# A change to a kernel

A Trainium2 kernel in raw Bass. Each change is traced through the code before it is run; then its result is given, and at the end why.

## The inputs

From the reference program:

~~~python
kernel_name = 'mk_gnn_preln_d4_gnn_r16_dd09b7'
~~~

The reference program's inputs, by name, type and shape:

~~~text
x: float32 [6250, 128]
src: int32 [106250]
dst: int32 [106250]
edge_type_500: int32 [106250]
L0_gnn_rel_emb: float32 [500, 128]
L0_gnn_W_neighbor: float32 [128, 128]
L0_gnn_loop_weight: float32 [128, 128]
L1_gnn_W_in: float32 [128, 256]
L1_gnn_b_in: float32 [256]
L1_gnn_router_W: float32 [3, 512, 8]
L1_gnn_router_b: float32 [3, 8]
L1_gnn_weak_W: float32 [3, 4, 256, 256]
L1_gnn_weak_b: float32 [3, 4, 256]
L1_gnn_strong_W1: float32 [3, 4, 256, 512]
L1_gnn_strong_b1: float32 [3, 4, 512]
L1_gnn_strong_W2: float32 [3, 4, 512, 256]
L1_gnn_strong_b2: float32 [3, 4, 256]
L1_gnn_conf_W: float32 [3, 256, 1]
L1_gnn_conf_b: float32 [3, 1]
L1_gnn_W_out: float32 [256, 128]
L1_gnn_b_out: float32 [128]
L2_gnn_W1: float32 [128, 128]
L2_gnn_b1: float32 [128]
L2_gnn_W2: float32 [128, 1]
L2_gnn_b2: float32 [1]
L2_gnn_W4: float32 [128, 128]
L2_gnn_b4: float32 [128]
L3_gnn_Wl: float32 [3, 128, 128]
L3_gnn_bl: float32 [3, 128]
L3_gnn_Wr: float32 [3, 128, 128]
~~~

## The kernel

This version passes the check below. Parts that the changes do not touch are left out, as marked.

~~~python
import concourse.bass as bass
from concourse import mybir
from contextlib import ExitStack, contextmanager
N = 6250
E = 106250
D = 128
H = 256
RELS = 500
NE = 8
NW = 4
P = 128
GROUP = 4
WIN = 64
RING = 16
HALF = RING // 2
GROUPS = RING // GROUP
TILES = -(-E // P)
TURNS = -(-TILES // RING)
PERIOD = (4, 4, 4, 5)
PERIODS = 11
STEP_GROUPS = (6,) + PERIOD * PERIODS + (4, 4, 4, 3)
STEPS = len(STEP_GROUPS)
FIRST_GROUP = [sum(STEP_GROUPS[:i]) for i in range(STEPS + 1)]
# ... lines 24 to 54 left out
FP = mybir.dt.float32
F16 = mybir.dt.float16
B16 = mybir.dt.bfloat16
PARTS = 3
LAST_GROUP = TURNS * GROUPS - 1
YH = 2 * D
# ... lines 61 to 65 left out
AX = mybir.AxisListType
# ... lines 67 to 82 left out
        self.eng, self.sem, self.n = eng, sem, 0
# ... lines 84 to 89 left out
        self.sem, self.names = sem, names.split()
# ... lines 91 to 98 left out
    def done(self, name, ins, wait=False):
        assert self.mine.names[self.next] == name, (self.mine.names[self.next], name)
        self.next += 1
        ins.then_inc(self.mine.sem, 1)
        if wait:
            self.need(self.mine, name)
# ... lines 105 to 110 left out
def gnn_kernel(nc, t, out):
    ctx = ExitStack()
    with ctx:
        def sb(name, shape, dt=FP):
            return ctx.enter_context(nc.sbuf_tensor(name, shape, dt))
        def dram(name, shape, dt=FP):
            return nc.dram_tensor(name, shape, dt, kind="Internal").ap()
        bank = [ctx.enter_context(nc.semaphore(f"signal{k}")) for k in range(32)]
        gathered = [ctx.enter_context(nc.semaphore(f"gathered{k}")) for k in range(RING)]
# ... lines 120 to 122 left out
        def sbuf(name, shape, dt=FP):
            uses[0] += 1
            return nc.sbuf_tensor(f"{name}_{uses[0]}", shape, dt)
# ... lines 126 to 156 left out
        ident = sb("ident", [P, P])
# ... lines 158 to 169 left out
        def setup():
            with ExitStack() as tmp:
# ... lines 172 to 197 left out
                with phase(nc, bank, "zeroed", "loaded", "filled", "pool_own", "consts", "own_s", "masked",
# ... lines 199 to 202 left out
                    def _(sp):
# ... lines 204 to 206 left out
                        sp.dma_start(irow[1][:, cols:TCOLS], vecs[1][E - ROW:E].rearrange("(o j) -> o j", o=1)
                                     .to_broadcast((P, ROW))).then_inc(filled, 16)
# ... lines 209 to 234 left out
                    def _(pool):
                        nc.gpsimd.memset(irow[0][:, cols:TCOLS], 0)
                        nc.gpsimd.memset(irow[2][:, cols:TCOLS], 0).then_inc(zeroed, 1)
                        nc.gpsimd.memset(ident[:, :], 0.0).then_inc(pool_own, 1)
# ... lines 239 to 248 left out
                        nc.gpsimd.affine_select(out=ident[:, :], in_=ident[:, :], compare_op=ALU.not_equal, fill=1.0,
# ... lines 250 to 258 left out
                    def _(dve):
# ... lines 260 to 265 left out
                        own(nc.vector.tensor_reduce(least, v, AX.X, ALU.min))
                        own(nc.vector.tensor_reduce(most, v, AX.X, ALU.max))
                        own(nc.vector.tensor_tensor(v, v, least.unsqueeze(2).to_broadcast([P, SETS, ROW]), ALU.subtract))
                        own(nc.vector.tensor_tensor(most, most, least, ALU.subtract))
                        own(nc.vector.tensor_reduce(span, most, AX.X, ALU.max))
# ... lines 271 to 277 left out
                        own(nc.vector.tensor_reduce(morer, ip[0:1, 7, 0:P], AX.X, ALU.max))
# ... lines 279 to 287 left out
                        for r in range(len(PERIOD)):
                            some = basef[:, FIRST_GROUP[1]:FIRST_GROUP[steps_of.stop]].rearrange("o (a g) -> o a g", g=span_of)
                            at = FIRST_GROUP[1 + r] - FIRST_GROUP[1]
                            own(nc.vector.tensor_reduce(minr[:, steps_of].rearrange("o (a r) -> o a r", r=len(PERIOD))[:, :, r],
                                                        some[:, :, at:at + PERIOD[r]], AX.X, ALU.min))
                        for i in (0, *range(steps_of.stop, STEPS)):
                            own(nc.vector.tensor_reduce(minr[:, i:i + 1], basef[:, FIRST_GROUP[i]:FIRST_GROUP[i + 1]], AX.X, ALU.min))
# ... lines 295 to 297 left out
                        own(nc.vector.scalar_tensor_tensor(out=touch, in0=ip[0:NB, 0, 0:STEPS], scalar=end_col[0:NB, :],
                                                           in1=iota_row0[0:NB, 0:STEPS], op0=ALU.is_le, op1=ALU.mult))
                        own(nc.vector.tensor_reduce(last_col, touch, AX.X, ALU.max))
                        nc.vector.tensor_tensor(last_col, last_col, iota_col0[0:NB, :], ALU.subtract).then_inc(asked, 1)
                        own(nc.vector.tensor_scalar(mayber, mayber, float(2 * STEPS), 1.0, ALU.mult, ALU.add))
# ... lines 303 to 309 left out
                        own(nc.vector.tensor_reduce(tailr, in_steps, AX.X, ALU.add))
                        nc.vector.tensor_copy(tail_start[0:1, :], tailr)
                        dve.wait_ge(spread, 3)
                        own(nc.vector.scalar_tensor_tensor(out=hit, in0=ip[0:STEPS, 2, 0:NB], scalar=step_no, in1=spare_less,
                                                           op0=ALU.is_equal, op1=ALU.mult))
                        nc.vector.tensor_reduce(block_col, hit, AX.X, ALU.add).then_inc(asked, 1)
# ... lines 316 to 318 left out
                    def _(pe):
# ... lines 320 to 322 left out
                        for k in range(3):
                            for a in range(SETS):
                                for q in range(GROUP):
                                    c = a * ROW + q * P
                                    nc.tensor.transpose(ip[:, SETS * k + a, q * P:(q + 1) * P], frow[k][:, c:c + P],
                                                        ident[:, :])
                        nc.tensor.transpose(ip[0:SETS, 6, 0:P], least, ident[:, :])
                        nc.tensor.transpose(ip[0:1, 7, 0:P], span, ident[:, :]).then_inc(transposed, 1)
# ... lines 331 to 333 left out
                        nc.tensor.transpose(ip[0:1, 1, 0:NB], last_col, ident[0:NB, 0:NB]).then_inc(spread, 1)
# ... lines 335 to 337 left out
                        nc.tensor.transpose(ip[0:1, 3, 0:STEPS], block_col, ident[0:STEPS, 0:STEPS]).then_inc(spread, 1)
# ... lines 339 to 357 left out
        def edge_pass(table, width, work, edge_net=None, prologue=None):
            n_sums = 2
            rounds = nc.values_load(more[0:1, 0:1], min_val=0, max_val=NPAD // WIN) + 1
            with ExitStack() as tmp:
                ring = tmp.enter_context(sbuf("ring", [P, RING, YH + 1], FP) if edge_net
                                         else sbuf("ring", [P, RING, PARTS * width], B16))
                onehot = tmp.enter_context(sbuf("onehot", [P, 2, HALF, WIN], FP if edge_net else B16))
                sums = tmp.enter_context(psum("sums", [P, 2, 512]))
                bufs = work.buffers(tmp)
                names = ["onehot_ready", "tiles_done", "added", "finished", "block_in", "late_in", "block_out",
                         "pe_result", "act_result", "dve_result", "pe_late", "act_late", "dve_late",
# ... lines 369 to 385 stand in the diff
                    tiles_done, added, finished = sem["tiles_done"], sem["added"], sem["finished"]
                    onehot_ready = sem["onehot_ready"]
                    work.bind(sem, bufs, loop == "edges")
                    def over(eng, per_tile, per_tile_last=None, flush=None):
                        def step(i, works):
                            due = [[w, 0] for w in works]
                            first, n = FIRST_GROUP[i] * GROUP, STEP_GROUPS[i] * GROUP
                            for j in range(n):
                                turn, k = divmod(first + j, RING)
# ... lines 395 to 398 left out
                            for w, _ in due:
                                assert next(w, None) is None, "all of a block's work has its place in the step"
# ... lines 401 to 404 left out
                        if loop == "edges":
# ... lines 406 to 429 left out
                            if flush:
                                flush()
# ... lines 432 to 444 left out
                    def _(pool):
                        if loop != "edges":
                            return
                        for i in turns(pool, 0, TURNS):
                            for k in range(RING):
                                pool.wait_ge(tiles_done, i * RING + (k + 1))
                                pool.nop(nofuse=True)
                                nc.gpsimd.indirect_dma_start(
                                    ring[:, k, 0:YH] if edge_net else ring[:, k, :], None, table,
                                    bass.IndirectOffsetOnAxis(ap=src_idx[:, i * RING + k:i * RING + k + 1].bitcast(U32), axis=0),
                                ).then_inc(gathered[k], 16)
                    @block.scalar
                    def _(act):
# ... lines 458 to 460 left out
                        def load_targets(i, h):
                            act.dma_start(relb[:, h, :].rearrange("p (g j) -> p g j", j=ROW),
                                          rel_rows[bass.ds(i * GROUPS + h * 2, 2), :].unsqueeze(0).to_broadcast((WIN, 2, ROW))
                                          ).then_inc(sem[f"rel_loaded{h}"], 16)
                        def load_window(i, g):
                            w = act.value_load(win[0:1, bass.ds(i * GROUPS + g, 1)], min_val=0, max_val=SPARE)
                            act.wait_ge(tiles_done, i * RING + GROUP * (g + 1))
                            act.dma_start(ywin[:, g, :], parts_yb[bass.ds(w, WIN), :]).then_inc(sem[f"ywin_loaded{g}"], 16)
                        def copy_sums(n):
                            act.wait_ge(tiles_done, RING + GROUP * (n + 1))
# ... lines 471 to 477 stand in the diff
                                    load_rel(i + 1, g // 2)
                                load_window(i + (g + 2) // GROUPS, (g + 2) % GROUPS)
# ... lines 480 to 493 stand in the diff
                                act.wait_ge(sem[f"ywin_loaded{k}"], TURNS * 16 + 16)
                    @block.sync
                    def _(sp):
                        if prologue and loop == "edges":
                            prologue(sp, sem["small_loaded"], sem["large_loaded"], sem["down_loaded"])
                        over(sp, lambda i, k: None)
                    @block.vector
                    def _(dve):
                        if loop == "blocks" and not edge_net:
                            first_round()
                        def one_hots(i, h):
                            dve.wait_ge(tiles_done, i * RING + HALF * (h + 1))
                            cols = rel[:, bass.ds(i * RING + h * HALF, HALF)].unsqueeze(2).to_broadcast([P, HALF, WIN])
                            places = iota_row[:, :].unsqueeze(1).to_broadcast([P, HALF, WIN])
                            if edge_net:
                                dve.wait_ge(sem[f"rel_loaded{h}"], i * 16 + 16)
# ... lines 510 to 530 stand in the diff
                                dve.wait_ge(tiles_done, i * RING + GROUP * (g + 3))
                                j = g * GROUP % HALF
                                nc.vector.tensor_tensor(onehot_w[:, g % 2, :, :], onehot[:, g // 2, j:j + GROUP, :],
                                                        weight[:, g % 2, :].unsqueeze(2).to_broadcast([P, GROUP, WIN]),
                                                        ALU.mult).then_inc(sem["weighted"], 1)
                            if q == 0 and g % 2 == 0:
# ... lines 537 to 544 stand in the diff
                                return
                            w = dve.value_load(win[0:1, bass.ds(i * GROUPS + g, 1)], min_val=0, max_val=SPARE)
                            dve.wait_ge(tiles_done, i * RING + (GROUP * (g + 1) + RING))
                            dve.wait_ge(added, i * GROUPS + (g + 2))
                            nc.vector.tensor_tensor(
                                acc[:, 0:n_sums, bass.ds(w, WIN)], acc[:, 0:n_sums, bass.ds(w, WIN)],
                                sums[:, g % 2, 0:n_sums * WIN].rearrange("p (a j) -> p a j", j=WIN),
                                ALU.add).then_inc(added, 1)
                        def add_sums(n):
                            w = dve.value_load(win[0:1, bass.ds(n, 1)], min_val=0, max_val=SPARE)
                            dve.wait_ge(sem["turned"], n + 1)
                            dve.wait_ge(added, n + 2)
                            nc.vector.tensor_tensor(acc[0:1, 1, bass.ds(w, WIN)], acc[0:1, 1, bass.ds(w, WIN)],
                                                    sums[0:1, n % 2, WIN:2 * WIN], ALU.add)
                            nc.vector.tensor_tensor(acc[:, 0, bass.ds(w, WIN)], acc[:, 0, bass.ds(w, WIN)],
                                                    sums[:, n % 2, 0:WIN], ALU.add).then_inc(added, 1)
                        if loop == "edges":
                            dve.sem_inc(added, 2)
                            one_hots(0, 0)
# ... lines 564 to 571 stand in the diff
                    def _(pe):
                        def tile_sum(ap, lhs, rhs, first, last=False):
                            return nc.tensor.matmul(ap, lhs, rhs, start=first, stop=last, skip_group_check=True)
                        def hidden_net(i, k):
# ... lines 576 to 589 stand in the diff
                            nc.tensor.transpose(sums[:, n % 2, 0:WIN], held_sums[:, n % 2, 0:D], ident[0:WIN, 0:WIN])
                            nc.tensor.matmul(sums[0:1, n % 2, WIN:2 * WIN], held_sums[:, n % 2, D:D + 1], ident[0:WIN, 0:WIN],
                                             start=True, stop=True).then_inc(sem["turned"], 1)
                        def net_tile(i, k, ahead=True):
                            g, q = divmod(k, GROUP)
                            if k + GROUP < RING:
                                hidden_net(i, k + GROUP)
# ... lines 597 to 602 stand in the diff
                                return
                            if n >= 2:
                                pe.wait_ge(sem["copied"], n - 1)
                            pe.wait_ge(sem["weighted"], n + 1)
                            for j in range(GROUP):
                                last = nc.tensor.matmul(by_target[:, g % 2, 0:D + 1], onehot_w[:, g % 2, j, :],
                                                        ring[:, g * GROUP + j, D:YH + 1], start=(j == 0), stop=(j == GROUP - 1))
                            last.then_inc(tiles_done, GROUP)
                        def tile(i, k):
                            g, q = divmod(k, GROUP)
                            if k % HALF == 0:
                                pe.wait_ge(onehot_ready, i * 2 + (k // HALF + 1))
                            if q == 0:
                                pe.wait_ge(added, i * GROUPS + (g + 1))
                            burst = width == H
                            if burst and q < GROUP - 1:
                                return
                            for j in range(k - q if burst else k, k + 1):
                                pe.wait_ge(gathered[j], i * 16 + 16)
                                hot = onehot[:, g // 2, j % HALF, :]
                                for a in range(width // D):
                                    for c in range(PARTS):
                                        lo = c * width + a * D
                                        last = tile_sum(sums[:, g % 2, a * WIN:(a + 1) * WIN], ring[:, j, lo:lo + D],
                                                        hot, j % GROUP == 0 and a == 0 and c == 0, j % GROUP == GROUP - 1)
                            if q == GROUP - 1:
                                last.then_inc(tiles_done, GROUP)
                        if loop == "edges":
                            pe.sem_inc(tiles_done, RING)
                            if edge_net:
                                for k in range(GROUP):
                                    hidden_net(0, k)
                        if edge_net:
                            over(pe, net_tile, lambda i, k: net_tile(i, k, ahead=False), lambda: turn_sums(LAST_GROUP))
                        else:
                            over(pe, tile)
                with nc.Fori(0, rounds):
                    with phase(nc, bank, *names, pool_dmas=gathered) as (block, sems):
                        programs(block, sems, "edges")
                    next_round()
                with phase(nc, bank, *names) as (block, sems):
                    programs(block, sems, "blocks")
        class Work:
# ... lines 646 to 704 left out
            def cut_dve(self, m, x, left, cut):
                m.done("cut0", nc.vector.tensor_copy(cut[0], x), wait=True)
                m.done("left", nc.vector.tensor_tensor(left, x, cut[0], ALU.subtract), wait=True)
                m.done("cut1", nc.vector.tensor_copy(cut[1], left), wait=True)
                m.done("cut2", nc.vector.tensor_tensor(cut[2], left, cut[1], ALU.subtract))
            NORM_DVE = "stats meanvar var_eps rstd shift"
            NORM_ACT = "norm_root h_row"
            def norm_dve(self, m, x, s, at):
# ... lines 713 to 719 left out
                m.done("shift", nc.vector.scalar_tensor_tensor(out=s[:, 11:12], in0=s[:, 6:7], scalar=-1.0,
                                                               in1=s[:, 10:11], op0=ALU.mult, op1=ALU.mult))
            def norm_act(self, m, x, s, h, at):
# ... lines 723 to 726 left out
                m.done("h_row", nc.scalar.activation(h, x, ACT.Relu, bias=s[:, 11:12], scale=s[:, 10:11]))
        def rows_of(table, b, lo=0, hi=None):
            return table[bass.ds(b * P, P), lo:(hi or table.shape[1])]
# ... lines 730 to 821 left out
        class Layer1(Work):
# ... lines 823 to 898 left out
            def mix(self, m, name, out, expert, e, so_far):
                m.done(name, nc.vector.scalar_tensor_tensor(out=out, in0=expert, scalar=self.b[0]["gate"][:, e:e + 1],
                                                            in1=so_far, op0=ALU.mult, op1=ALU.add), wait=True)
            def on_dve(self, dve, m, i, b, added):
# ... lines 903 to 935 left out
                m.done("gate0", nc.vector.tensor_tensor(col[:, 6:7], col[:, 4:5], col[:, 5:6], ALU.mult), wait=True)
                m.done("gate1", nc.vector.tensor_tensor(col[:, 7:8], col[:, 6:7], s["ecol"][:, 0:1], ALU.mult), wait=True)
                m.done("pick0", nc.vector.tensor_scalar(s["g1"][:, :], iota_row0[:, 0:NE], s["topf"][:, 0:1], col[:, 6:7],
                                                        ALU.is_equal, ALU.mult))
                m.done("pick1", nc.vector.tensor_scalar(s["g2"][:, :], iota_row0[:, 0:NE], s["topf"][:, 1:2], col[:, 7:8],
                                                        ALU.is_equal, ALU.mult), wait=True)
# ... lines 942 to 1032 left out
            def late_pe(self, pe, m, i, b, routed):
# ... lines 1034 to 1047 left out
                for a in range(2):
                    ins = nc.tensor.transpose(p["misc"][:, a * P:(a + 1) * P], s["row"][:, a * P:(a + 1) * P], ident[:, :])
# ... lines 1050 to 1052 left out
                for k in range(2):
                    ins = nc.tensor.matmul(p["misc"][:, 0:D], s["ht2"][:, k, :], self.last["w_out"][:, k, :],
# ... lines 1055 to 1058 left out
                m.done("h2_t", nc.tensor.transpose(p["misc"][:, 0:P], s["hn"][:, :], ident[:, :]))
                yield 14
                m.need(self.act2, "h2_t_sb")
                m.done("h2_w", nc.tensor.matmul(p["misc"][:, 0:D], s["hnt"][:, :], self.last["w1"], start=True, stop=True))
            def late_sp(self, sp, m, i, b):
                s, _ = self.b
                n = 3 if self.last else 2
                if self.last:
# ... lines 1067 to 1073 left out
                    self.stored(m, [(rows_of(parts_yb, b), s["cut"][:, :]), (rows_of(rows_yh, b), s["yh"][:, :])])
# ... lines 1075 to 1087 left out
            def late_act(self, act, m, i, b):
# ... lines 1089 to 1093 left out
                m.done("row_t_sb", nc.scalar.copy(s["ht2"][:, :, :], p["misc"][:, 0:H].rearrange("p (a j) -> p a j", j=P)))
# ... lines 1095 to 1099 left out
                m.done("h_row", nc.scalar.activation(s["hn"][:, :], s["x"][:, :], ACT.Relu, bias=s["st"][:, 11:12],
# ... lines 1101 to 1103 left out
                m.done("h2_t_sb", nc.scalar.copy(s["hnt"][:, :], p["misc"][:, 0:P]))
            def late_dve(self, dve, m, i, b):
# ... lines 1106 to 1118 left out
                m.done("x_part", nc.vector.tensor_tensor(s["u"][:, :], p["misc"][:, 0:D], self.last["b_out"], ALU.add), wait=True)
# ... lines 1120 to 1126 left out
                yield 8
                m.need(self.act2, "norm_root")
                m.done("rstd", nc.vector.reciprocal(st[:, 10:11], st[:, 9:10]), wait=True)
                m.done("shift", nc.vector.scalar_tensor_tensor(out=st[:, 11:12], in0=st[:, 6:7], scalar=-1.0,
                                                               in1=st[:, 10:11], op0=ALU.mult, op1=ALU.mult))
# ... lines 1132 to 1138 stand in the diff
        class Layer2(Work):
            BEGIN = 4
            PE = "agg_t w_col h_t h_w4"
            ACT = "sums_in cleared norm_root h_row"
            DVE = "w_sb h_t_sb part0 part1 part2 new_x " + Work.NORM_DVE + Work.CUT
            def __init__(self, w4, b4):
                self.w4, self.b4 = w4, b4
# ... lines 1146 to 1174 left out
            def on_dve(self, dve, m, i, b, added):
# ... lines 1176 to 1183 left out
                m.done("part0", nc.vector.scalar_tensor_tensor(out=s["u"][:, :], in0=s["h"][:, :], scalar=s["col"][:, :],
                                                               in1=p["pb"][:, 0:P], op0=ALU.mult, op1=ALU.subtract))
                yield 12
                m.need(self.pe, "h_w4")
                m.done("part1", nc.vector.tensor_tensor(s["v"][:, :], p["pa"][:, P:P + D], self.b4, ALU.add), wait=True)
                m.done("part2", nc.vector.scalar_tensor_tensor(out=s["v"][:, :], in0=s["v"][:, :],
                                                               scalar=node_deg[:, bass.ds(b, 1)], in1=s["u"][:, :],
                                                               op0=ALU.mult, op1=ALU.add), wait=True)
# ... lines 1192 to 1196 left out
            def on_pe(self, pe, m, i, b, added):
# ... lines 1198 to 1200 left out
                m.done("agg_t", nc.tensor.transpose(p["pb"][:, 0:P], s["agg"][:, :], ident[:, :]))
                m.done("w_col", nc.tensor.matmul(p["pb"][:, P:P + 1], s["wsum"][0:1, :], ones[0:1, 0:1], start=True, stop=True))
                self.loaded(m, 2)
                m.done("h_t", nc.tensor.transpose(p["pa"][:, 0:P], s["h"][:, :], ident[:, :]))
                yield 11
                m.need(self.dve, "h_t_sb")
                m.done("h_w4", nc.tensor.matmul(p["pa"][:, P:P + D], s["ht"][:, :], self.w4, start=True, stop=True))
        def edge_codes(block_base, column_of, places, begin, wn, wl, w_in, b_in, embp):
            stage = acc[:, :, :].rearrange("p a n -> p (a n)")
            assert 3 * TCOLS <= NB * D
            src_i, dst_i, type_i = (stage[:, k * TCOLS:(k + 1) * TCOLS].bitcast(I32) for k in range(3))
            fine = TCOLS // FINE
            with ExitStack() as tmp:
                def part(name, shape, dt=FP):
                    return tmp.enter_context(sbuf(name, shape, dt))
# ... lines 1216 to 1231 left out
                with phase(nc, bank, "own_s", "consts", "shifted", "masked", "compared", "counted", "coded", "spilled",
# ... lines 1233 to 1255 left out
                    def _(dve):
                        own = Chain(dve, own_s)
                        def low(field, value):
                            own(nc.vector.tensor_scalar(int1[:, :], value, P - 1, None, ALU.bitwise_and))
                            own(nc.vector.tensor_copy(code16[:, :, 2 * field:2 * field + 4],
                                                      int1[:, :].unsqueeze(2).to_broadcast([P, TCOLS, 4])))
# ... lines 1262 to 1272 left out
                        own(nc.vector.scalar_tensor_tensor(out=f0[:, :], in0=f2, scalar=float(NODE_BLOCKS), in1=f0[:, :],
                                                           op0=ALU.mult, op1=ALU.add))
                        own(nc.vector.scalar_tensor_tensor(out=f1, in0=f1, scalar=float(TINY), in1=f2,
                                                           op0=ALU.mult, op1=ALU.add))
# ... lines 1277 to 1280 left out
                        nc.vector.tensor_tensor(small.rearrange("p g (b t) -> p g b t", t=2),
                                                gmax2[:, :, :].unsqueeze(2).to_broadcast([P, fine, TINY_BLOCKS // 2, 2]),
                                                blocks[:, :].rearrange("p (b t) -> p b t", t=2).unsqueeze(1)
                                                .to_broadcast([P, fine, TINY_BLOCKS // 2, 2]), ALU.is_lt).then_inc(compared, 1)
                        nc.vector.scalar_tensor_tensor(out=code[:, :, 4], in0=db[:, :], scalar=float(TYPE_COLS),
                                                       in1=f1, op0=ALU.mult, op1=ALU.add)
                        nc.vector.scalar_tensor_tensor(out=code[:, :, 5], in0=db[:, :], scalar=float(NODE_BLOCKS * TINY),
                                                       in1=f0[:, :], op0=ALU.mult, op1=ALU.add).then_inc(coded, 1)
# ... lines 1289 to 1347 left out
        def first_layer(block_base, column_of, places, begin, embp, wn, wl, w_in, b_in):
# ... lines 1349 to 1358 left out
            with ExitStack() as tmp:
# ... lines 1360 to 1398 left out
                with phase(nc, bank, *names) as (block, sems):
# ... lines 1400 to 1409 left out
                    first, second, remained, third, stored = (sem[n] for n in ("first", "second", "remained", "third", "stored"))
# ... lines 1411 to 1507 left out
                    def _(dve):
                        def window(w):
                            b, n = divmod(w, BATCH)
                            r = b % HELD
                            if n == 0:
                                dve.wait_ge(sem[f"edges{r}"], (b // HELD + 1) * (16 * BATCH))
                                base = block_base[:, b * BATCH:(b + 1) * BATCH, :]
                                nc.vector.tensor_tensor(held[:, r, :, :, 4:6], held[:, r, :, :, 4:6],
                                                        base.unsqueeze(2).to_broadcast([P, BATCH, LANES, 2]),
                                                        ALU.subtract).then_inc(localised, 1)
                                nc.vector.tensor_copy(pairs_of[:, b % 2, :, 0:8], held16[:, r, :, 0:8])
                                dve.wait_ge(localised, 2 * b + 1)
                                nc.vector.tensor_copy(pairs_of[:, b % 2, :, 8:10], held[:, r, :, :, 4].rearrange("p n l -> p (n l)")
                                                      .unsqueeze(2).to_broadcast([P, BATCH * LANES, 2])).then_inc(localised, 1)
# ... lines 1522 to 1533 left out
                        def layer(h):
# ... lines 1535 to 1552 left out
                            m.done("scaled", nc.vector.tensor_tensor(
                                u[:, 0:nb, :], even_ps[:, 0:nb * D].rearrange("p (b d) -> p b d", d=D),
                                norm.unsqueeze(2).to_broadcast([P, nb, D]), ALU.mult), wait=True)
# ... lines 1556 to 1596 left out
                        def norm():
# ... lines 1598 to 1615 left out
                            nc.vector.tensor_scalar(mean, mean, -0.5, None, ALU.mult).then_inc(var_s, 1)
# ... lines 1617 to 1619 left out
                            nc.vector.tensor_tensor(shift, mean, rstd, ALU.mult).then_inc(scaled, 1)
                            for q in range(parts):
                                yield 12 + 3 * q
                                dve.wait_ge(first, q + 1)
                                nc.vector.tensor_tensor(r_nodes[:, chunk(q), :], h_nodes[:, chunk(q), :], parts_in[:, chunk(q), 0, :],
                                                        ALU.subtract).then_inc(remained, 1)
                                yield 14 + 3 * q
                                dve.wait_ge(second, q + 1)
                                nc.vector.tensor_tensor(parts_in[:, chunk(q), 2, :], r_nodes[:, chunk(q), :],
                                                        parts_in[:, chunk(q), 1, :], ALU.subtract).then_inc(third, 1)
                        def sum_of_counts():
                            dve.wait_ge(evicted, halves * windows)
                            nc.vector.tensor_reduce(total[:, :], tally[:, :], AX.X, ALU.add).then_inc(sem["summed"], 1)
# ... lines 1633 to 1765 left out
                    def _(act):
# ... lines 1767 to 1827 left out
                        def norm():
# ... lines 1829 to 1833 left out
                            for q in range(parts):
# ... lines 1835 to 1840 left out
                                nc.scalar.copy(parts_in[:, chunk(q), 0, :], h_nodes[:, chunk(q), :]).then_inc(first, 1)
# ... lines 1842 to 1859 left out
        def far_sums(table, tmp, relations=None):
            ring = tmp.enter_context(sbuf("far_ring", [P, GROUP, PARTS * D], B16))
# ... lines 1862 to 1867 left out
            with ExitStack() as own:
                sums = own.enter_context(psum("far_ps", [P, 512]))
                rounds = nc.values_load(far[0:1, 0:1], min_val=1, max_val=NPAD // WIN + 1)
                with nc.Fori(0, rounds):
                    with phase(nc, bank, "idx_ready", "hot_ready", "summed", "added", pool_dmas=gathered) as (block, sems):
# ... lines 1873 to 1885 left out
                        def _(pool):
                            with pool.Fori(0, steps(pool)) as i:
                                pool.wait_ge(idx_ready, i + 1)
                                for k in range(GROUP):
# ... lines 1890 to 1893 left out
                                    ).then_inc(gathered[k], 16)
                                    if relations is not None:
# ... lines 1896 to 1899 left out
                                        ).then_inc(gathered[GROUP + k], 16)
# ... lines 1901 to 1915 left out
                        def _(pe):
                            with pe.Fori(0, steps(pe)) as i:
                                pe.wait_ge(hot_ready, i + 1)
                                for k in range(GROUP):
                                    pe.wait_ge(gathered[k], i * 16 + 16)
                                    if relations is not None:
                                        pe.wait_ge(gathered[GROUP + k], i * 16 + 16)
# ... lines 1923 to 1933 left out
        def blocks_again(work):
            with ExitStack() as tmp:
                bufs = work.buffers(tmp)
                names = ["added", "finished", "block_in", "block_out", "pe_result", "act_result", "dve_result"]
                with phase(nc, bank, *names) as (block, sems):
                    work.bind(dict(zip(names, sems)), bufs, False)
                    def over(eng):
                        start = eng.value_load(far[0:1, 2:3], min_val=0, max_val=SPARE_BLOCK)
                        work.credits(eng)
                        with eng.Fori(0, SPARE_BLOCK + 1 - start) as i:
                            b = nc.s_assert_within(start + i, 0, SPARE_BLOCK,
                                                   skip_runtime_bounds_check_because="i ends at SPARE_BLOCK")
                            for _ in work.part(eng, i, b, None):
                                pass
# ... lines 1948 to 1959 left out
        def dense_pass(l, w3, bufs):
# ... lines 1961 to 1971 left out
            with ExitStack() as tmp:
                ps = tmp.enter_context(psum("agg_ps", [P, 2, 512]))
                xt_ps, xw_ps, aw_ps, sq_ps = (tmp.enter_context(psum(n, [P, 512])) for n in ("xt_ps", "xw_ps", "aw_ps", "sq_ps"))
                with phase(nc, bank, *names) as (block, sems):
# ... lines 1976 to 2090 left out
                    def _(dve):
# ... lines 2092 to 2094 left out
                        for g in range(halves + 1):
                            h = g - 1
                            if g:
# ... lines 2098 to 2131 left out
                                else:
                                    own(nc.vector.tensor_scalar(rows[:, blk, :], u[:, 0:nb, :], 0.0, None, ALU.max))
                                    own(nc.vector.tensor_copy(nxt[:, blk, 0, :], rows[:, blk, :]))
                                    own(nc.vector.tensor_tensor(left[:, 0:nb, :], rows[:, blk, :], nxt[:, blk, 0, :],
                                                                ALU.subtract))
                                    own(nc.vector.tensor_copy(nxt[:, blk, 1, :], left[:, 0:nb, :]))
                                    nc.vector.tensor_tensor(nxt[:, blk, 2, :], left[:, 0:nb, :], nxt[:, blk, 1, :],
                                                            ALU.subtract).then_inc(sem["row_done"], 1)
                            if g < halves:
# ... lines 2141 to 2143 left out
                                nc.vector.scalar_tensor_tensor(out=agg[:, at:at + HALF_COLS], in0=ps[:, g % 2, 0:HALF_COLS],
                                                               scalar=counts_hold[:, :], in1=acc[:, 0, node:node + HALF_COLS],
                                                               op0=ALU.mult, op1=ALU.add).then_inc(sem["agg_in"], 1)
# ... lines 2147 to 2171 left out
        def expert_tables(lay, pairs):
# ... lines 2173 to 2184 left out
            with phase(nc, bank, "loaded") as (block, (loaded,)):
# ... lines 2186 to 2194 left out
                def _(dve):
                    nc.vector.tensor_copy(w["ident16"], ident[:, :])
                    first_round()
            return w
        def load_experts(l, w):
            def prologue(sp, small, large, down):
# ... lines 2201 to 2210 left out
                go(w["weak_b"][:, :, :].rearrange("p e f -> p (e f)"), bcast_vec(t["L1_gnn_weak_b"][l, :, :].rearrange("e f -> (e f)")))
                go(w["down_b"][:, :, :].rearrange("p e f -> p (e f)"), bcast_vec(t["L1_gnn_strong_b2"][l, :, :].rearrange("e f -> (e f)")))
                go(w["router_b"][:, 0:NE], bcast_vec(t["L1_gnn_router_b"][l, :]))
                go(w["router_b"][:, NE:NE + 1], bcast_vec(t["L1_gnn_conf_b"][l, :]))
# ... lines 2215 to 2221 left out
                assert (count[small], count[large], count[down]) == (w["small"], w["large"], w["down"]), count
            return prologue
        def layer3_weights(lay, nrm):
            w3 = [lay.enter_context(sbuf("w3", [P, 3, D])) for _ in range(3)]
            with ExitStack() as tmp:
                raw = tmp.enter_context(sbuf("raw", [P, 3, 2, D]))
                pt = tmp.enter_context(psum("pt", [P, 3, 512]))
                with phase(nc, bank, "loaded", "done", "stored") as (block, (loaded, done, stored)):
# ... lines 2230 to 2233 left out
                    def _(sp):
                        sp.dma_start(parts128[1][SPARE:NPAD, :], parts128[0][SPARE:NPAD, :]).then_inc(stored, 16)
                        for l in range(3):
                            sp.dma_start(raw[:, l, 0, :], t["L3_gnn_Wl"][l, :, :]).then_inc(loaded, 16)
                            sp.dma_start(raw[:, l, 1, :], t["L3_gnn_Wr"][l, :, :]).then_inc(loaded, 16)
                            sp.dma_start(w3[l][:, 2, :], bcast_vec(t["L3_gnn_bl"][l, :])).then_inc(loaded, 16)
# ... lines 2240 to 2242 left out
                    def _(pe):
                        pe.wait_ge(loaded, 16 * 9)
                        for l in range(3):
                            for a in range(2):
                                last = nc.tensor.transpose(pt[:, l, a * D:(a + 1) * D], raw[:, l, a, :], ident[:, :])
# ... lines 2248 to 2257 left out
        with ExitStack() as lay:
            def weight(name, shape, dt=FP):
                return lay.enter_context(sbuf(name, shape, dt))
            wn, wl, w_in, b_in = (weight("wn", [P, D]), weight("wl", [P, D]), weight("w_in", [P, H]), weight("b_in", [P, H]))
            embp = weight("embp", [P, REL_BLOCKS, PARTS, D], B16)
# ... lines 2263 to 2265 left out
                places = tables.enter_context(sbuf("places", [P, LANES, 5, TYPE_COLS], F16))
                begin = tables.enter_context(sbuf("begin", [1, TINY_BLOCKS], I32))
                edge_codes(block_base, column_of, places, begin, wn, wl, w_in, b_in, embp)
                first_layer(block_base, column_of, places, begin, embp, wn[:, :], wl[:, :], w_in[:, :], b_in[:, :])
            with ExitStack() as tmp:
# ... lines 2271 to 2277 stand in the diff
                return lay.enter_context(sbuf(name, shape))
            w_out, b_out, w1, b1 = weight("w_out", [P, 2, D]), weight("b_out", [P, D]), weight("w1", [P, D]), weight("b1", [P, D])
            w = expert_tables(lay, [(w_out[:, :, :], t["L1_gnn_W_out"].rearrange("(k p) d -> p k d", p=P)),
# ... lines 2281 to 2287 stand in the diff
                edge_pass(parts256[l % 2], H, Layer1(l % 2, (l + 1) % 2, w, last if l == 2 else None),
                          prologue=load_experts(l, w))
        with net:
            edge_pass(rows_yh, H, Layer2(w4[:, :], b4[:, :]), edge_net=(w2[:, :], b2[:, :]))
        with ExitStack() as lay:
            dense_layers(lay)
def bcast_vec(vec):
    return vec.rearrange("(o j) -> o j", o=1).to_broadcast((P, vec.shape[0]))
_INS = ['x', 'src', 'dst', 'edge_type_500', 'L0_gnn_rel_emb', 'L0_gnn_W_neighbor', 'L0_gnn_loop_weight',
        'L1_gnn_W_in', 'L1_gnn_b_in', 'L1_gnn_router_W', 'L1_gnn_router_b', 'L1_gnn_weak_W', 'L1_gnn_weak_b',
        'L1_gnn_strong_W1', 'L1_gnn_strong_b1', 'L1_gnn_strong_W2', 'L1_gnn_strong_b2', 'L1_gnn_conf_W',
        'L1_gnn_conf_b', 'L1_gnn_W_out', 'L1_gnn_b_out', 'L2_gnn_W1', 'L2_gnn_b1', 'L2_gnn_W2', 'L2_gnn_b2',
        'L2_gnn_W4', 'L2_gnn_b4', 'L3_gnn_Wl', 'L3_gnn_bl', 'L3_gnn_Wr']
def kernel(**inputs):
# ... lines 2302 to 2307 left out
    for name in _INS:
        a = _np.ascontiguousarray(inputs[name])
        arrays[f"in_{name}"] = a
        handles[name] = nc.dram_tensor(f"in_{name}", a.shape, _mybir.dt.from_np(a.dtype), kind="ExternalInput").ap()
# ... lines 2312 to 2315 left out
~~~

## The check

Each version is built for the chip and then run in the instruction-level simulator with its race detector on. The run must end, and the outputs must be finite and agree with the reference within bounds. A version can fail by a data race, a semaphore race, a deadlock, NaN or inf, wrong values, a read of memory that it has not written, or a refusal by the build. The simulator fills memory that was never written with NaN and refuses most reads of bytes that still belong to an earlier tile.

## Change 1, to the kernel above

~~~diff
--- before.py
+++ after.py
@@ -369,17 +369,18 @@
                          "small_loaded", "large_loaded", "down_loaded"]
                 if edge_net:
                     (w2, b2) = edge_net
+                    assert w2.shape[1] == 1
                     onehot_t = tmp.enter_context(sbuf("onehot_t", [WIN, 2, HALF * P], B16))
                     relb = tmp.enter_context(sbuf("relb", [WIN, 2, HALF * P]))
                     ywin = tmp.enter_context(sbuf("ywin", [WIN, GROUPS, PARTS * D], B16))
-                    hidden = tmp.enter_context(sbuf("hidden", [P, GROUP, D]))
-                    dot = tmp.enter_context(sbuf("dot", [P, 2, GROUP]))
+                    hidden = tmp.enter_context(sbuf("hidden", [P, 2, GROUP * P]))
+                    dot_at = 2 * P
                     weight = tmp.enter_context(sbuf("weight", [P, 2, GROUP]))
                     onehot_w = tmp.enter_context(sbuf("onehot_w", [P, 2, GROUP, WIN]))
                     zt = tmp.enter_context(psum("zt", [P, 2, GROUP, P]))
                     by_target = tmp.enter_context(psum("by_target", [WIN, 2, 512]))
                     held_sums = tmp.enter_context(sbuf("held_sums", [WIN, 2, D + 1]))
-                    names += ["rel_loaded0", "rel_loaded1", "z_done", "net_own", "dot_done", "weight_done",
+                    names += ["rel_loaded0", "rel_loaded1", "z_done", "hidden_done", "dot_done", "weight_done",
                               "weighted", "copied", "turned"] + [f"ywin_loaded{g}" for g in range(GROUPS)]
                 def programs(block, sems, loop):
                     sem = dict(zip(names, sems))
@@ -471,7 +472,7 @@
                             if n >= 2:
                                 act.wait_ge(sem["turned"], n - 1)
                             nc.scalar.copy(held_sums[:, n % 2, :], by_target[:, n % 2, 0:D + 1]).then_inc(sem["copied"], 1)
-                        def tile(i, k):
+                        def tile(i, k, ahead=True):
                             g, q = divmod(k, GROUP)
                             if edge_net and q == 0:
                                 if g % 2 == 0:
@@ -480,14 +481,22 @@
                                 if i * GROUPS + g >= 1:
                                     copy_sums(i * GROUPS + g - 1)
                                 act.wait_ge(sem["dot_done"], i * GROUPS + (g + 1))
-                                nc.scalar.activation(weight[:, g % 2, :], dot[:, g % 2, :], ACT.Sigmoid,
+                                nc.scalar.activation(weight[:, g % 2, :], sums[:, g % 2, dot_at:dot_at + GROUP], ACT.Sigmoid,
                                                      bias=b2).then_inc(sem["weight_done"], 1)
+                            if edge_net and q == GROUP - 1 and (ahead or g < GROUPS - 1):
+                                relu_hidden(i * GROUPS + g + 1)
+                        def relu_hidden(n):
+                            act.wait_ge(sem["z_done"], n + 1)
+                            nc.scalar.activation(hidden[:, n % 2, :], zt[:, n % 2, :, :].rearrange("p q j -> p (q j)"),
+                                                 ACT.Relu).then_inc(sem["hidden_done"], 1)
                         if loop == "edges":
                             if edge_net:
                                 for k in range(2):
                                     load_targets(0, k)
                                     load_window(0, k)
-                        over(act, tile, flush=(lambda: copy_sums(LAST_GROUP)) if edge_net else None)
+                                relu_hidden(0)
+                        over(act, tile, lambda i, k: tile(i, k, ahead=False),
+                             flush=(lambda: copy_sums(LAST_GROUP)) if edge_net else None)
                         if edge_net and loop == "edges":
                             for k in range(2):
                                 act.wait_ge(sem[f"rel_loaded{k}"], TURNS * 16 + 16)
@@ -510,21 +519,7 @@
                                 nc.vector.tensor_scalar(onehot_t[:, h, :], relb[:, h, :], iota_col[0:WIN, 0:1], None,
                                                         ALU.is_equal)
                             nc.vector.tensor_tensor(onehot[:, h, :, :], places, cols, ALU.is_equal).then_inc(onehot_ready, 1)
-                        def dots(i, g):
-                            n = i * (2 * GROUPS) + 2 * g
-                            k = g * GROUP
-                            dve.wait_ge(sem["z_done"], i * GROUPS + (g + 1))
-                            nc.vector.tensor_tensor(hidden[:, :, :], zt[:, g % 2, :, :], ring[:, k:k + GROUP, 0:D],
-                                                    ALU.subtract).then_inc(sem["net_own"], 1)
-                            dve.wait_ge(sem["net_own"], n + 1)
-                            nc.vector.scalar_tensor_tensor(
-                                out=hidden[:, :, :], in0=hidden[:, :, :], scalar=0.0,
-                                in1=w2.unsqueeze(1).to_broadcast([P, GROUP, D]), op0=ALU.max,
-                                op1=ALU.mult).then_inc(sem["net_own"], 1)
-                            dve.wait_ge(sem["net_own"], n + 2)
-                            nc.vector.tensor_reduce(dot[:, g % 2, :], hidden[:, :, :], AX.X,
-                                                    ALU.add).then_inc(sem["dot_done"], 1)
-                        def tile(i, k, ahead=True):
+                        def tile(i, k):
                             g, q = divmod(k, GROUP)
                             if edge_net and q == 0:
                                 dve.wait_ge(sem["weight_done"], i * GROUPS + (g + 1))
@@ -537,8 +532,6 @@
                                 one_hots(i + g // 2, 1 - g // 2)
                             if q < GROUP - 1:
                                 return
-                            if edge_net and (ahead or g < GROUPS - 1):
-                                dots(i + (g + 1) // GROUPS, (g + 1) % GROUPS)
                             if edge_net:
                                 if i * GROUPS + g >= 1:
                                     add_sums(i * GROUPS + g - 1)
@@ -564,8 +557,7 @@
                         if edge_net:
                             if loop == "edges":
                                 nc.vector.memset(ring[:, :, YH:YH + 1], 1.0)
-                                dots(0, 0)
-                            over(dve, tile, lambda i, k: tile(i, k, ahead=False), lambda: add_sums(LAST_GROUP))
+                            over(dve, tile, flush=lambda: add_sums(LAST_GROUP))
                         else:
                             over(dve, tile)
                     @block.tensor
@@ -576,14 +568,25 @@
                             g, q = divmod(k, GROUP)
                             if k % HALF == 0:
                                 pe.wait_ge(onehot_ready, i * 2 + (k // HALF + 1))
-                            pe.wait_ge(gathered[k], i * 16 + 16)
                             if q == 0:
                                 pe.wait_ge(sem[f"ywin_loaded{g}"], i * 16 + 16)
-                            for c in range(PARTS):
-                                last = nc.tensor.matmul(zt[:, g % 2, q, :], onehot_t[:, g // 2, (k % HALF) * P:(k % HALF + 1) * P],
-                                                        ywin[:, g, c * D:(c + 1) * D], start=(c == 0), stop=(c == PARTS - 1))
+                                for c in range(PARTS):
+                                    nc.tensor.matmul(zt[:, g % 2, :, :].rearrange("p q j -> p (q j)"), ywin[:, g, c * D:(c + 1) * D],
+                                                     onehot_t[:, g // 2, (k % HALF) * P:(k % HALF + GROUP) * P],
+                                                     start=(c == 0), stop=False, skip_group_check=True)
+                            pe.wait_ge(gathered[k], i * 16 + 16)
+                            last = nc.tensor.matmul(zt[:, g % 2, q, :], ring[:, k, 0:D], ident[:, :], start=False, stop=True,
+                                                    skip_group_check=True)
                             if q == GROUP - 1:
                                 last.then_inc(sem["z_done"], 1)
+                        def dots(n):
+                            pe.wait_ge(sem["hidden_done"], n + 1)
+                            if n >= 2:
+                                pe.wait_ge(sem["weight_done"], n - 1)
+                            for q in range(GROUP):
+                                last = nc.tensor.matmul(sums[:, n % 2, dot_at + q:dot_at + q + 1], hidden[:, n % 2, q * P:(q + 1) * P],
+                                                        w2, start=True, stop=True)
+                            last.then_inc(sem["dot_done"], 1)
                         def turn_sums(n):
                             pe.wait_ge(sem["copied"], n + 1)
                             pe.wait_ge(added, n + 1)
@@ -597,6 +600,8 @@
                             elif ahead:
                                 hidden_net(i + 1, k + GROUP - RING)
                             n = i * GROUPS + g
+                            if q == 0:
+                                dots(n)
                             if q == 2 and n >= 1:
                                 turn_sums(n - 1)
                             if q < GROUP - 1:
@@ -1132,7 +1137,7 @@
                 yield 15
                 m.need(self.pe2, "h2_w")
                 dve.wait_ge(self.sem["block_out"], i * 48 + 16)
-                m.done("next_y", nc.vector.tensor_copy(s["yh"][:, 0:D], p["misc"][:, 0:D]))
+                m.done("next_y", nc.vector.tensor_scalar(s["yh"][:, 0:D], p["misc"][:, 0:D], -1.0, None, ALU.mult))
                 m.done("y_b1", nc.vector.tensor_tensor(s["u"][:, :], p["misc"][:, 0:D], self.last["b1"], ALU.add), wait=True)
                 self.cut_dve(m, s["u"][:, :], s["left"][:, 0:D], [s["cut"][:, c * D:(c + 1) * D] for c in range(PARTS)])
                 m.done("next_h", nc.vector.tensor_copy(s["yh"][:, D:H], s["hn"][:, :]))
@@ -2271,7 +2276,7 @@
                 far_sums(parts128[0], tmp, relations=emb_rows)
             blocks_again(Layer0(wn[:, :], wl[:, :], w_in[:, :], b_in[:, :]))
         net = ctx.enter_context(ExitStack())
-        w4, b4, w2, b2 = (net.enter_context(sbuf(n, s)) for n, s in (("w4", [P, D]), ("b4", [P, D]), ("w2", [P, D]),
+        w4, b4, w2, b2 = (net.enter_context(sbuf(n, s)) for n, s in (("w4", [P, D]), ("b4", [P, D]), ("w2", [P, 1]),
                                                                      ("b2", [P, 1])))
         with ExitStack() as lay:
             def weight(name, shape):
@@ -2281,7 +2286,7 @@
                                     (b_out[:, :], bcast_vec(t["L1_gnn_b_out"])), (w1[:, :], t["L2_gnn_W1"]),
                                     (b1[:, :], bcast_vec(t["L2_gnn_b1"])), (w4[:, :], t["L2_gnn_W4"]),
                                     (b4[:, :], bcast_vec(t["L2_gnn_b4"])),
-                                    (w2[:, :], bcast_vec(t["L2_gnn_W2"].rearrange("p o -> (p o)"))),
+                                    (w2[:, :], t["L2_gnn_W2"]),
                                     (b2[:, :], bcast_vec(t["L2_gnn_b2"]))])
             last = {"w_out": w_out, "b_out": b_out[:, :], "w1": w1[:, :], "b1": b1[:, :]}
             for l in range(3):
~~~

### Trace

**Step 1. The diff in order.**
- Setup: `hidden` becomes `[P, 2, GROUP * P]` (4096 bytes a partition, from 2048). `dot` goes, and `dot_at = 256` names columns in `sums`. `net_own` becomes `hidden_done`.
- ACT: sigmoid reads `sums[:, g % 2, 256:260]`. New `relu_hidden(n)` reads `zt[n % 2]` and writes `hidden[n % 2]`. `tile` gains `ahead`.
- DVE: `dots` and its waits on `z_done` and `net_own` are removed.
- PE: `hidden_net` fills `zt` transposed. New `dots(n)` writes `sums[:, n % 2, 256:260]`, called at q == 0.
- `next_y` is negated; `w2` becomes `[P, 1]`, loaded from `t["L2_gnn_W2"]`.

**Step 2. Shapes and arithmetic of `zt`.** The first matmul has lhsT `ywin[:, g, c*D:(c+1)*D]` (64 x 128) and rhs `onehot_t` (64 x 512), so the output is 128 x 512 fp32, exactly one 2 KiB bank. Then `ring[:, k, 0:D]` against `ident` adds the transpose of tile k into columns q*128 onward with `start=False`. By the Trainium skill's PSUM page, the c == 0 matmul clears the bits of the bank and sets them on all 512 columns, so the later ones accumulate. With -y stored by `next_y`, the sum is y_b1(target) - y(source), as the old subtract gave. The sign closes.

**Step 3. `dots` arithmetic and operands.** `hidden[:, n % 2, q*P:(q+1)*P]` is (feature x edge), `w2` is (128 x 1), and the output is one column per q with edges on partitions. That is the layout of `weight`. Each `start=True` clears bits over the whole bank; `turn_sums` also runs single-shot groups there, so no open partial sum is lost. ACT may read PSUM. `w2` is loaded by `expert_tables` before use.

**Step 4. `zt` and `hidden` reuse.** Take n = 5 on PE. `hidden_net` for group 6 writes `zt[0]`, last read by `relu_hidden(4)`. `dots(4)` earlier on PE waited `hidden_done >= 5`, so that read is finished. `relu_hidden(5)` writes `hidden[1]`, last read by `dots(3)`; ACT waited `dot_done >= 5` at turn 4, which covers it. Both close.

**Step 5. Removed DVE waits.** Does `onehot_w` still see a finished `onehot`? `weight_done` n+1 follows `dot_done`, then `hidden_done`, `z_done`, and PE's wait on `onehot_ready`. Yes. Does ACT overwrite `weight[n % 2]` while DVE reads it for n-2? `dot_done` n+1 comes after PE's `pe.wait_ge(sem["weighted"], n + 1)` of turn n-1, a value of n. Closed.

**Step 6. Deadlock.** PE turn n: `dots(n)` needs `relu_hidden(n)`, at the end of ACT turn n-1, which needs `z_done` n+1, raised by PE in turn n-1 at q == 3, before its `weighted` wait. First trip: four `hidden_net(0, k)` calls, then `relu_hidden(0)`. Last: `ahead=False` stops the relu at g == 3, matching the missing `hidden_net`. ACT's `copy_sums(n-1)` needs only PE turn n-1. `turn_sums(n-1)` needs `copied` n, from the start of ACT turn n. No cycle. The placement of block work inside `over` is left out.

**Step 7. Who else uses the banks of `sums`?** Bank n % 2 holds group n's turned sums in columns 0:128 and now group n's dots in 256:260. Accesses to one bank:
- PE `turn_sums(n)`, guarded by `pe.wait_ge(added, n + 1)`. `added` starts at 2 and `add_sums(m)` leaves it at m+3, so n+1 means `add_sums(n-2)` is complete.
- DVE `add_sums(n-2)`, two reads of bank n % 2.
- PE `dots(n)`, which waits only `hidden_done >= n+1` and `weight_done >= n-1`.
- ACT sigmoid(n), after `dot_done`.

Is `dots(n)` ordered after `add_sums(n-2)`? It does not wait on `added`.

**Step 8. Run by hand with n = 3.** PE turn 2:
- At q == 2, `turn_sums(1)` waits `added >= 2`, true from the start, writes bank 1 and raises `turned` to 2.
- At q == 3, PE waits `weighted >= 3`, sums into `by_target` and raises `tiles_done`.

PE turn 3, q == 0: `hidden_net` for the next group, then `dots(3)` writes bank 1 after `hidden_done >= 4`.

DVE turn 2: at q == 0 it raises `weighted` to 3, then, since g is 2, runs `one_hots(i + 1, 0)`. Only at q == 3 does it reach `add_sums(1)`, which waits `turned >= 2` and reads bank 1. So `weighted` 3 is raised before `add_sums(1)` and releases PE.

Does another wait of PE cover it? In turn 3 the `onehot_ready` wait for half 0 of the next turn is met by the `one_hots` of DVE turn 2, issued before `add_sums(1)`. `gathered` comes from Pool, which waits on PE's `tiles_done`. `ywin_loaded` and `hidden_done` come from ACT, whose printed waits up to there are on `tiles_done`, `turned`, `z_done` and `dot_done`. None follows `added` 4. The next wait that does is `turn_sums(3)`, two turns' work later.

So a TensorE write into bank 1 and a VectorE read of bank 1 are unordered, on all 128 partitions. The columns differ, but the PSUM page states that two engines in one bank and quadrant collide even at disjoint columns.

**Step 9. The ACT read.** Sigmoid(3) reads bank 1 after `dots(3)`, likewise without order against `add_sums(1)`; that page counts ScalarE and VectorE reads together as a collision too. Against `turn_sums(3)` it is ordered, through `weight_done`, `weighted` and PE's q == 3 wait of turn 3.

**Step 10. Remaining points.** SBUF grows by about 1.5 KiB a partition; the total is not formable here. `next_y` uses `tensor_scalar` with one PSUM input, which is legal. Semaphore counts per group are one each and have one producer. Finiteness is unchanged.

**Step 11. Weighing.** Values, sign, deadlock and slot reuse close on the printed lines. The open place is `dots(n)`, and the sigmoid behind it, in a bank that `add_sums(n-2)` may still be reading. DVE puts a long `one_hots` between releasing PE and that read on even groups, so overlap is plausible in time, not only on paper. The bytes themselves are disjoint, so a detector that looked only at bytes would let it through; that is the remaining doubt. The forecast is a PSUM bank conflict reported as a data race.

Verdict before the run: it fails with a data race (chance of passing: 38 in 100).

### Result

The version failed with a data race.

~~~text
PsumBankConflict: PSUM bank conflict (core 0): PE WRITE(sums_168) and the earlier DVE READ(sums_168) both use PSUM bank 0, partitions 0-31, and nothing orders them: the earlier instruction is DVE instruction #8381 and engine PE is only synchronized with DVE instructions through #8379.
Prior Instruction I-117775 : DVE TensorTensor out=[dt.float32@acc_set:R[DVE_tmp_117778][[12800, 128], [1, 64]]] in=[dt.float32@acc_set:R[DVE_tmp_117778][[12800, 128], [1, 64]], dt.float32@sums_168_set:[[1024, 128], [1, 64]]] op=AluOpType.add  update:S[signal2]++1
Current Instruction I-125853 :  PE Matmult wait:S[signal21]>=1 out=[dt.float32@sums_168_set+256:[[1024, 128], [1, 1]]] in=[dt.float32@w2_72_set:[[1, 128], [1, 1]], dt.float32@hidden_186_set:[[1024, 128], [1, 128]]] start_tensor_calc=True stop_tensor_calc=True tile_size=(128, 128) tile_position=(0, 0) 
~~~

## Trying a fix

Steps 7 and 8 found this: `dots(2)` writes `sums_168_set+256`, bank 0, while DVE #8381, the second add of `add_sums(0)`, may still read it; PE knows DVE only through #8379. A repair must make `dots(n)` wait for `added` at n+1.

~~~diff
--- before.py
+++ after.py
@@ -582,4 +582,5 @@
                         def dots(n):
                             pe.wait_ge(sem["hidden_done"], n + 1)
+                            pe.wait_ge(added, n + 1)
                             if n >= 2:
                                 pe.wait_ge(sem["weight_done"], n - 1)
~~~

`added` starts at 2 and `add_sums(n-2)` raises it to n+1, so both DVE reads of the bank finish before `dots(n)`, and sigmoid(n) inherits that order through `dot_done`. `add_sums(n-2)` needs only `turn_sums(n-2)`, issued in PE turn n-1, so no cycle forms on printed lines. Groups 0 and 1 pass on the initial 2. The remaining risks are left-out block work and a later fault that the early stop hid; both weigh less than the closed order. Chance of passing: 85 in 100.

The patched version passed the check.

The run confirms that `pe.wait_ge(added, n + 1)` in `dots(n)` cures the fault; the patched version was not run on a chip. It gives up the overlap of `dots(n)` with `add_sums(n-2)`, which the shared bank forbids, and nothing of the change. The forecast's "needs only `turn_sums(n-2)`" is false: `add_sums(n-2)` also waits `added >= n` and stands behind DVE's wait on `weight_done` n. Its "must" is too strong: any other wait that puts `dots(n)` and the sigmoid behind it after `add_sums(n-2)` would remove this conflict too. Taking the write for `dots(2)` rests on the left-out `phase` handing out semaphores in the order of `names`.

## Why change 1 failed

The rule comes from the Trainium skill's PSUM page: two engines may not use one PSUM bank and quadrant unordered, even at disjoint columns. In the first kernel the dots were made on DVE in SBUF, so the edge net's only PE writes to `sums` were those of the guarded `turn_sums`. On a chip an overlap raises `PSUM_COLLISION` and can corrupt the read (not run).

The trace in hindsight. The trace's forecast was right, and steps 7 and 8 decided it. Its example is n = 3 with `add_sums(1)`; the reported pair is likely one group earlier, with no `one_hots` between.

Step 8 is false in "The next wait that does is `turn_sums(3)`, two turns' work later": PE's `weighted >= 4` at q == 3 of turn 3 already follows `add_sums(1)` in DVE's order, and `turn_sums(3)` itself comes six tiles after `dots(3)`, in turn 4 at q == 2. The gap at `dots(3)` stands.

Step 9's unordered sigmoid read needs no wait of its own: in the patched version it follows `dots(n)` through `dot_done`, and so follows `add_sums(n-2)`. The first result settles step 11's doubt: between two engines in PSUM the detector judges banks and quadrants, not bytes. Step 6 rested partly on the left-out parts of `over`, and the patched run ended without a deadlock. Step 10 formed no space total; the build took the version.

To carry over. When a new matmul result is placed in spare columns of a PSUM bank already in use, list every other access to that bank in the same 32-partition quadrants, TensorE's own included. Check that the new write, and the new read of its result, are each ordered before or after every one of them that a different engine makes, by a wait of their own or through other waits.
